# A change to a kernel

A Trainium2 kernel in Tile for eight cores. Each change is traced through the code before it is run; then its result is given, and at the end why.

## The inputs

From the reference program:

~~~python
kernel_name = 'mk_xattn_ffn_d2_seqx_r8_1b7051'
~~~

The reference program's inputs, by name, type and shape, before any split over the cores:

~~~text
x: bfloat16 [4, 512, 128]
ctx_1024: bfloat16 [4, 32, 128]
L0_xattn_Wq: bfloat16 [128, 128]
L0_xattn_bq: bfloat16 [128]
L0_xattn_Wk: bfloat16 [128, 128]
L0_xattn_bk: bfloat16 [128]
L0_xattn_Wv: bfloat16 [128, 128]
L0_xattn_bv: bfloat16 [128]
L0_xattn_Wo: bfloat16 [128, 128]
L0_xattn_bo: bfloat16 [128]
L0_ffn_We: bfloat16 [8, 128, 128]
L0_ffn_be: bfloat16 [8, 128]
L0_ffn_Wg: bfloat16 [128, 8]
L0_ffn_bg: bfloat16 [8]
L1_xattn_conv_w: bfloat16 [4, 128, 128]
L1_xattn_conv_b: bfloat16 [128]
L1_ffn_w_router: bfloat16 [8, 128]
L1_ffn_w1: bfloat16 [8, 128, 176]
L1_ffn_w2: bfloat16 [8, 176, 128]
L1_ffn_w3: bfloat16 [8, 128, 176]
~~~

## The kernel

This version passes the check below. Lines that stand in the diff are not repeated here, as marked.

~~~python
import numpy as np
import concourse.bass as bass
from concourse import mybir
BF = mybir.dt.bfloat16
F32 = mybir.dt.float32
HF = mybir.dt.float16
ALU = mybir.AluOpType
# ... lines 8 to 314 stand in the diff
        nc.sync.dma_start(
            out=out.rearrange("b (h j p) d -> p (b h) j d", h=2, p=128),
            in_=every[:].rearrange("p r (j d) -> p r j d", j=2),
        )
~~~

## The check

Each version is built for the chip and then run in the instruction-level simulator with its race detector on. The run must end, and the outputs must be finite and agree with the reference within bounds. A version can fail by a data race, a semaphore race, a deadlock, NaN or inf, wrong values, a read of memory that it has not written, or a refusal by the build. The simulator fills memory that was never written with NaN and refuses most reads of bytes that still belong to an earlier tile. Tile gives a tile its slot at its first write; tiles of one tag take their slots in the order in which the code first writes them, while other ready work may be reordered; a deadlock over slots is found when the kernel is built.

## Change 1, to the kernel above

~~~diff
--- before.py
+++ after.py
@@ -8,307 +8,370 @@
 ACTF = mybir.ActivationFunctionType
 AX = mybir.AxisListType
 EPS = 1e-5
+STR = [1, 2, 4, 5, 6, 8, 9]
 def input_shard_spec():
     return {
         "x": (("core_a", "core_b"), "hbm", None),
         "ctx_1024": (("core_a", "core_b"), None, None),
     }
 def _tables():
-    b16 = np.float16
     p = np.arange(128)
     eye = np.eye(128, dtype=np.float32)
-    mk = (((p[:, None] // 8) == np.arange(16)[None, :])).astype(np.float32)
-    g = np.arange(4)
     h = np.arange(16)
-    mv = (h[None, None, :] == 4 * g[None, :, None] + (p[:, None, None] // 32)).astype(np.float32)
+    mk = ((p[:, None] // 8) == h[None, :]).astype(np.float32)
+    mv = (h[None, None, :] == 4 * np.arange(4)[None, :, None] + (p[:, None, None] // 32)).astype(np.float32)
     ob = np.repeat(mv, 8, axis=2).reshape(128, 512)
-    c = np.arange(512)
-    ns = np.zeros((128, 512), np.float32)
-    ns[:16] = -((c[None, :] // 32) == h[:, None]).astype(np.float32)
-    base = np.concatenate([eye, -eye, 0.5 * eye, mk, mv.reshape(128, 64), ob, np.ones((128, 128), np.float32), ns], axis=1)
+    base = np.concatenate([eye, mk, ob], axis=1)
+    ns = -((np.arange(512)[None, :] // 32) == h[:, None]).astype(np.float32)
+    lo = np.zeros((128, 14), np.float32)
+    for i, c in enumerate(STR):
+        e = (128 * c) // 176
+        lo[:, i] = (128 * c + p) < 176 * (e + 1)
+        lo[:, 7 + i] = 1 - lo[:, i]
     par = []
     for pid in range(8):
         hh = pid % 2
         s = 8 if hh == 0 else 32
-        t = np.arange(128)
-        sa = (t[:, None] == t[None, :] + s).astype(np.float32)
-        sb = (t[:, None] == t[None, :] + s - 128).astype(np.float32)
+        sa = (p[:, None] == p[None, :] + s).astype(np.float32)
+        sb = (p[:, None] == p[None, :] + s - 128).astype(np.float32)
         e2 = np.zeros((128, 128), np.float32)
+        e1 = np.zeros((128, 128), np.float32)
         if hh == 1:
-            for r in range(32):
-                e2[r, 96 + r] = 1.0
-        e1 = np.zeros((128, 8, 128), np.float32)
-        if hh == 0:
-            for r in range(8):
-                e1[r, pid + 1, 120 + r] = 1.0
-        par.append(np.concatenate([sa, sb, e2, e1.reshape(128, 1024)], axis=1))
-    return base.astype(b16), np.stack(par).astype(b16)
+            e2[np.arange(32), 96 + np.arange(32)] = 1.0
+        else:
+            e1[np.arange(8), 120 + np.arange(8)] = 1.0
+        par.append(np.concatenate([sa, sb, e2, e1, lo], axis=1))
+    return base.astype(np.float16), ns.astype(np.float16), np.stack(par).astype(np.float16)
 def kernel(tc, ins, outs):
     nc = tc.nc
     out = outs[0]
-    base_np, par_np = _tables()
+    base_np, ns_np, par_np = _tables()
     base_d = nc.inline_tensor(base_np, name="cbase")
+    ns_d = nc.inline_tensor(ns_np, name="cnsel")
     par_d = nc.inline_tensor(par_np, name="cpar")
-    NB = base_np.shape[1]
-    NP = par_np.shape[2]
     V, S, T, G = nc.vector, nc.scalar, nc.tensor, nc.gpsimd
     with (
         tc.sbuf_pool(name="cst", bufs=1) as cp,
-        tc.sbuf_pool(name="wk", bufs=2) as wk,
-        tc.psum_pool(name="psa", bufs=5) as psa,
-        tc.psum_pool(name="psb", bufs=3) as psb,
+        tc.psum_pool(name="psa", bufs=2) as psa,
+        tc.psum_pool(name="psb", bufs=2) as psb,
     ):
-        xin = cp.tile([128, 2, 128], BF, name="xin")
-        nc.sync.dma_start(out=xin[:], in_=ins["x"].rearrange("b (j p) d -> p (b j) d", p=128))
-        base = cp.tile([128, NB], HF, name="base")
-        nc.scalar.dma_start(out=base[:], in_=base_d[:, :])
-        ctx = cp.tile([32, 128], BF, name="ctx")
-        nc.sync.dma_start(out=ctx[:], in_=ins["ctx_1024"].rearrange("b k d -> (b k) d"))
-        o = 0
-        eye = base[:, 0:128]
-        neye = base[:, 128:256]
-        heye = base[:, 256:384]
-        mk = base[:, 384:400]
-        mv = base[:, 400:464].rearrange("p (g h) -> p g h", g=4)
-        ob = base[:, 464:976].rearrange("p (g c) -> p g c", g=4)
-        ones = base[0:1, 976:1104]
-        nsel = base[0:16, 1104:1616].rearrange("p (g c) -> p g c", g=4)
-        def ld(eng, name, shape, src):
-            t = cp.tile(shape, BF, name=name)
+        def bankA(j, name, shape, dt=F32):
+            return psa.tile(shape, dt, name=f"{name}{j}", tag=f"A{j}")
+        def bankB(j, name, shape, dt=F32):
+            return psb.tile(shape, dt, name=f"{name}{j}", tag=f"B{j}")
+        def sb(name, shape, dt=HF):
+            return cp.tile(shape, dt, name=name)
+        def ld(name, shape, src, dt=BF, eng=nc.sync):
+            t = cp.tile(shape, dt, name=name)
             eng.dma_start(out=t[:], in_=src)
             return t
-        wk_ = ld(nc.scalar, "Wk", [128, 128], ins["L0_xattn_Wk"][:, :])
-        wq_ = ld(nc.sync, "Wq", [128, 128], ins["L0_xattn_Wq"][:, :])
-        wv_ = ld(nc.scalar, "Wv", [128, 128], ins["L0_xattn_Wv"][:, :])
-        bq = ld(nc.sync, "bq", [128, 1], ins["L0_xattn_bq"].rearrange("(d o) -> d o", o=1))
-        bk = ld(nc.sync, "bk", [128, 1], ins["L0_xattn_bk"].rearrange("(d o) -> d o", o=1))
-        bv = ld(nc.sync, "bv", [1, 128], ins["L0_xattn_bv"].rearrange("(o d) -> o d", o=1))
-        wo_ = ld(nc.sync, "Wo", [128, 128], ins["L0_xattn_Wo"][:, :])
-        bo = ld(nc.sync, "bo", [1, 128], ins["L0_xattn_bo"].rearrange("(o d) -> o d", o=1))
-        wg = ld(nc.sync, "Wg", [128, 8], ins["L0_ffn_Wg"][:, :])
-        bg = ld(nc.sync, "bg", [1, 8], ins["L0_ffn_bg"].rearrange("(o d) -> o d", o=1))
-        we = ld(nc.sync, "We", [128, 8, 128], ins["L0_ffn_We"].rearrange("e d o -> d e o"))
-        be = ld(nc.sync, "be", [8, 128], ins["L0_ffn_be"][:, :])
-        cw = ld(nc.sync, "cw", [128, 4, 128], ins["L1_xattn_conv_w"].rearrange("k d o -> d k o"))
-        cb = ld(nc.sync, "cb", [1, 128], ins["L1_xattn_conv_b"].rearrange("(o d) -> o d", o=1))
-        wr8 = ld(nc.sync, "wr8", [8, 128], ins["L1_ffn_w_router"][:, :])
-        w1 = ld(nc.sync, "w1", [128, 8, 176], ins["L1_ffn_w1"].rearrange("e d h -> d e h"))
+        xin = ld("xin", [128, 2, 128], ins["x"].rearrange("b (j p) d -> p (b j) d", p=128))
+        base = ld("base", [128, 656], base_d[:, :], HF)
+        eye = base[:, 0:128]
+        mk = base[:, 128:144]
+        ob = base[:, 144:656].rearrange("p (g c) -> p g c", g=4)
+        ctx = ld("ctx", [32, 128], ins["ctx_1024"].rearrange("b k d -> (b k) d"))
+        wk_ = ld("Wk", [128, 128], ins["L0_xattn_Wk"][:, :])
+        wq_ = ld("Wq", [128, 128], ins["L0_xattn_Wq"][:, :])
+        nsel_t = ld("nsel", [16, 512], ns_d[:, :], HF)
+        nsel = nsel_t[:].rearrange("p (g c) -> p g c", g=4)
+        wv_ = ld("Wv", [128, 128], ins["L0_xattn_Wv"][:, :])
+        wo_ = ld("Wo", [128, 128], ins["L0_xattn_Wo"][:, :])
+        wg = ld("Wg", [128, 8], ins["L0_ffn_Wg"][:, :])
+        we = ld("We", [128, 8, 128], ins["L0_ffn_We"].rearrange("e d o -> d e o"))
+        cw = ld("cw", [128, 4, 128], ins["L1_xattn_conv_w"].rearrange("k d o -> d k o"))
+        wr8 = ld("wr8", [8, 128], ins["L1_ffn_w_router"][:, :])
+        w1 = ld("w1", [128, 8, 176], ins["L1_ffn_w1"].rearrange("e d h -> d e h"))
+        w3 = ld("w3", [128, 8, 176], ins["L1_ffn_w3"].rearrange("e d h -> d e h"))
+        w2 = ld("w2", [128, 11, 128], ins["L1_ffn_w2"].rearrange("e h d -> (e h) d").rearrange("(c p) d -> p c d", p=128))
         w1f = w1[:].rearrange("p e h -> p (e h)")
-        PADW = 112
-        w3 = cp.tile([128, 9 * 288], BF, name="w3p")
-        G.memset(w3[:], 0.0)
-        w3v = w3[:, PADW:PADW + 8 * 288].rearrange("p (e h) -> p e h", e=8)[:, :, 0:176]
-        nc.sync.dma_start(out=w3v, in_=ins["L1_ffn_w3"].rearrange("e d h -> d e h"))
-        w2 = ld(nc.sync, "w2", [128, 11, 128], ins["L1_ffn_w2"].rearrange("e h d -> (e h) d").rearrange("(c p) d -> p c d", p=128))
+        w3f = w3[:].rearrange("p e h -> p (e h)")
+        def ldrow(name, n, src):
+            return ld(name, [1, n], src, eng=nc.gpsimd)
+        bk = ldrow("bk", 128, ins["L0_xattn_bk"].rearrange("(o d) -> o d", o=1))
+        bq = ldrow("bq", 128, ins["L0_xattn_bq"].rearrange("(o d) -> o d", o=1))
+        bv = ldrow("bv", 128, ins["L0_xattn_bv"].rearrange("(o d) -> o d", o=1))
+        bo = ldrow("bo", 128, ins["L0_xattn_bo"].rearrange("(o d) -> o d", o=1))
+        be = ldrow("be", 1024, ins["L0_ffn_be"].rearrange("e d -> (e d)").rearrange("(o d) -> o d", o=1))
+        bg = ldrow("bg", 8, ins["L0_ffn_bg"].rearrange("(o d) -> o d", o=1))
+        cb = ldrow("cb", 128, ins["L1_xattn_conv_b"].rearrange("(o d) -> o d", o=1))
         pid = nc.gpsimd.partition_id()
-        par = cp.tile([128, NP], HF, name="par")
+        par = sb("par", [128, 526])
         nc.gpsimd.dma_start(out=par[:], in_=par_d[bass.ds(pid, 1), :, :].rearrange("a p c -> p (a c)"))
         sha = par[:, 0:128]
         shb = par[:, 128:256]
         e2 = par[0:32, 256:384]
-        e1 = par[0:8, 384:1408].rearrange("p (r c) -> p r c", r=8)
-        def pbank(pool, name, shape, dt=F32):
-            return pool.tile(shape, dt, name=name, tag="bank")
-        eyeb = cp.tile([32, 32], BF, name="eyeb")
-        V.tensor_copy(eyeb[:], eye[0:32, 0:32])
-        ctp = pbank(psb, "ctp", [128, 32], BF)
-        T.transpose(ctp[:], ctx[:], eyeb[0:32, 0:32])
-        ctxT = cp.tile([128, 4, 32], HF, name="ctxT")
-        V.tensor_copy(ctxT[:], ctp[:].unsqueeze(1).to_broadcast([128, 4, 32]))
-        kp = pbank(psb, "kp", [128, 32])
-        T.matmul(kp[:], lhsT=wk_[:], rhs=ctxT[:, 0, :], start=True, stop=True)
-        kT = cp.tile([128, 32], HF, name="kT")
-        V.tensor_scalar(out=kT[:], in0=kp[:], scalar1=bk[:, 0:1], scalar2=None, op0=ALU.add)
-        kf = cp.tile([128, 16, 32], HF, name="kf")
-        V.tensor_tensor(out=kf[:], in0=kT[:].unsqueeze(1).to_broadcast([128, 16, 32]),
-                        in1=mk.unsqueeze(2).to_broadcast([128, 16, 32]), op=ALU.mult)
-        vp = pbank(psb, "vp", [128, 128])
-        T.matmul(vp[:], lhsT=ctxT[:].rearrange("p a k -> p (a k)"), rhs=wv_[:], start=True, stop=False)
-        T.matmul(vp[:], lhsT=ones[:], rhs=bv[:], start=False, stop=True)
-        vs = cp.tile([128, 128], HF, name="vs")
-        S.copy(vs[:], vp[:])
-        vb = cp.tile([128, 4, 128], HF, name="vb")
-        V.tensor_tensor(out=vb[:], in0=vs[:].unsqueeze(1).to_broadcast([128, 4, 128]), in1=ob, op=ALU.mult)
-        wrp = pbank(psb, "wrp", [128, 8], BF)
-        T.transpose(wrp[:], wr8[:], eyeb[0:8, 0:8])
-        wr = cp.tile([128, 8], HF, name="wr")
-        V.tensor_copy(wr[:], wrp[:])
-        mhalf = cp.tile([128, 1], F32, name="mhalf")
-        G.memset(mhalf[:], -0.5)
-        def layernorm(src, name):
-            st = wk.tile([128, 6], F32, name=name + "st")
+        e1 = par[0:8, 384:512]
+        ptid = nc.tensor.partition_id()
+        ones = sb("ones", [1, 128])
+        V.memset(ones[:], 1.0)
+        epst = sb("epst", [128, 1], F32)
+        V.memset(epst[:], EPS)
+        mhalf = sb("mhalf", [128, 1], F32)
+        V.memset(mhalf[:], -0.5)
+        recv = sb("recv", [8, 9, 128])
+        V.memset(recv[:, 8, :], 0.0)
+        def ln_stats(src, nm):
+            st = sb(nm + "st", [128, 6], F32)
             V.bn_stats(out=st[:], in_=src)
-            mvt = wk.tile([128, 2], F32, name=name + "mv")
+            mvt = sb(nm + "mv", [128, 2], F32)
             V.bn_aggr(out=mvt[:], in_=st[:])
-            rs = wk.tile([128, 1], F32, name=name + "rs")
-            G.tensor_scalar(out=rs[:], in0=mvt[:, 1:2], scalar1=EPS, scalar2=None, op0=ALU.add)
-            G.tensor_tensor(out=rs[:], in0=rs[:], in1=mhalf[:], op=ALU.pow)
-            xn = wk.tile([128, 128], HF, name=name + "xn")
+            return mvt
+        def ln_rstd(mvt, nm, pool=False):
+            rs = sb(nm + "rs", [128, 1], F32)
+            if pool:
+                G.tensor_tensor(out=rs[:], in0=mvt[:, 1:2], in1=epst[:], op=ALU.add)
+                G.tensor_tensor(out=rs[:], in0=rs[:], in1=mhalf[:], op=ALU.pow)
+                return rs
+            lv = sb(nm + "lv", [128, 1], F32)
+            S.activation(lv[:], mvt[:, 1:2], ACTF.Ln, bias=epst[:, 0:1])
+            S.activation(rs[:], lv[:], ACTF.Exp, scale=-0.5)
+            return rs
+        def ln_apply(src, mvt, rs, nm):
+            xn = sb(nm + "xn", [128, 128])
             V.tensor_scalar(out=xn[:], in0=src, scalar1=mvt[:, 0:1], scalar2=rs[:, 0:1], op0=ALU.subtract, op1=ALU.mult)
             return xn
-        def transp(xn, name, dst=None):
-            pt = pbank(psb, name + "pt", [128, 128], HF)
-            T.transpose(pt[:], xn[:], eye[:])
-            if dst is None:
-                t = wk.tile([128, 128], HF, name=name + "T")
-                dst = t[:]
-            V.tensor_copy(dst, pt[:])
-            return dst
+        def transp(j, xn, nm, eng=V):
+            pt = bankB(j, nm + "pt", [128, 128], HF)
+            T.transpose(pt[:], xn[:], eye)
+            t = sb(nm + "T", [128, 128])
+            if eng is V:
+                V.tensor_copy(t[:], pt[:])
+            else:
+                S.copy(t[:], pt[:])
+            return t
+        def kv_setup():
+            ctp = bankB(0, "ctp", [128, 4, 32])
+            T.matmul(ctp[:], lhsT=ctx[:], rhs=eye[0:32, 0:32].unsqueeze(1).to_broadcast([32, 4, 32]), start=True, stop=True)
+            ctxT = sb("ctxT", [128, 128])
+            V.tensor_copy(ctxT[:], ctp[:].rearrange("p a k -> p (a k)"))
+            kp = bankB(0, "kp", [128, 32])
+            T.matmul(kp[:], lhsT=wk_[:], rhs=ctxT[:, 0:32], start=True, stop=False)
+            T.matmul(kp[:], lhsT=bk[:], rhs=ones[:, 0:32], start=False, stop=True)
+            yield
+            kf = sb("kf", [128, 16, 32])
+            V.tensor_tensor(out=kf[:], in0=kp[:].unsqueeze(1).to_broadcast([128, 16, 32]),
+                            in1=mk.unsqueeze(2).to_broadcast([128, 16, 32]), op=ALU.mult)
+            W["kf"] = kf
+            vp = bankB(1, "vp", [128, 128])
+            T.matmul(vp[:], lhsT=ctxT[:], rhs=wv_[:], start=True, stop=False)
+            T.matmul(vp[:], lhsT=ones[:], rhs=bv[:], start=False, stop=True)
+            yield
+            vb = sb("vb", [128, 4, 128])
+            V.tensor_tensor(out=vb[:], in0=vp[:].unsqueeze(1).to_broadcast([128, 4, 128]), in1=ob, op=ALU.mult)
+            W["vb"] = vb
+            yield
+        W = {}
         x2 = [None, None]
         ln3 = [None, None]
-        for j in (1, 0):
+        def weighted(j, nm, yb, w, acc):
+            ye = sb(f"{nm}ye{j}", [128, 8, 128])
+            for e in range(8):
+                src = yb[e // 4][:, e % 4, :]
+                if e % 2 == 0:
+                    S.activation(ye[:, e, :], src, ACTF.Copy, scale=w[:, e:e + 1])
+                else:
+                    V.tensor_scalar(out=ye[:, e, :], in0=src, scalar1=w[:, e:e + 1], scalar2=None, op0=ALU.mult)
+            for e in range(8):
+                T.matmul(acc[:], lhsT=eye, rhs=ye[:, e, :], start=(e == 0), stop=(e == 7))
+        def layer0(j):
             xj = xin[:, j, :]
-            xn = layernorm(xj, f"a{j}")
-            xnT = transp(xn, f"a{j}")
-            qp = pbank(psb, f"qp{j}", [128, 128])
-            T.matmul(qp[:], lhsT=wq_[:], rhs=xnT, start=True, stop=True)
-            qT = wk.tile([128, 128], HF, name=f"qT{j}")
-            V.tensor_scalar(out=qT[:], in0=qp[:], scalar1=bq[:, 0:1], scalar2=None, op0=ALU.add)
-            sp = pbank(psa, f"sp{j}", [128, 16, 32])
+            mvt = ln_stats(xj, f"a{j}")
+            yield
+            rs = ln_rstd(mvt, f"a{j}")
+            xn = ln_apply(xj, mvt, rs, f"a{j}")
+            yield
+            xnT = transp(j, xn, f"a{j}")
+            yield
+            qp = bankB(j, "qp", [128, 128])
+            T.matmul(qp[:], lhsT=bq[:], rhs=ones[:], start=True, stop=False)
+            T.matmul(qp[:], lhsT=wq_[:], rhs=xnT[:], start=False, stop=True)
+            qT = sb(f"qT{j}", [128, 128])
+            S.copy(qT[:], qp[:])
+            yield
+            kf, vb = W["kf"], W["vb"]
+            sp = bankA(j, "sp", [128, 16, 32])
             T.matmul(sp[:].rearrange("p h k -> p (h k)"), lhsT=qT[:], rhs=kf[:].rearrange("p h k -> p (h k)"), start=True, stop=True)
-            m = wk.tile([128, 16], HF, name=f"m{j}")
+            stp = bankA(j, "stp", [128, 4, 128])
+            for g in range(4):
+                T.matmul(stp[:, g, :], lhsT=kf[:, 4 * g:4 * g + 4, :].rearrange("p h k -> p (h k)"), rhs=qT[:], start=(g == 0), stop=False)
+            m = sb(f"m{j}", [128, 16])
             V.tensor_reduce(out=m[:], in_=sp[:], axis=AX.X, op=ALU.max)
-            mtp = pbank(psb, f"mtp{j}", [16, 128], HF)
+            yield
+            mtp = bankB(j, "mtp", [16, 128], HF)
             T.transpose(mtp[:], m[:], eye)
-            mT = wk.tile([16, 128], HF, name=f"mT{j}")
+            mT = sb(f"mT{j}", [16, 128])
             V.tensor_copy(mT[:], mtp[:])
-            stp = pbank(psa, f"stp{j}", [128, 4, 128])
+            yield
             for g in range(4):
-                T.matmul(stp[:, g, :], lhsT=kf[:, 4 * g:4 * g + 4, :].rearrange("p h k -> p (h k)"), rhs=qT[:], start=True, stop=False)
-                T.matmul(stp[:, g, :], lhsT=nsel[:, g, :], rhs=mT[:], start=False, stop=True)
-            pT = wk.tile([128, 4, 128], HF, name=f"pT{j}")
+                T.matmul(stp[:, g, :], lhsT=nsel[:, g, :], rhs=mT[:], start=False, stop=(g == 3))
+            pT = sb(f"pT{j}", [128, 4, 128])
             S.activation(pT[:], stp[:], ACTF.Exp, scale=float(1.0 / np.sqrt(8.0)))
-            nd = pbank(psa, f"nd{j}", [128, 2, 128])
+            yield
+            nd = bankA(j, "nd", [128, 2, 128])
             for g in range(4):
                 T.matmul(nd[:, 1, :], lhsT=ob[:, g, :], rhs=pT[:, g, :], start=(g == 0), stop=(g == 3))
             for g in range(4):
                 T.matmul(nd[:, 0, :], lhsT=vb[:, g, :], rhs=pT[:, g, :], start=(g == 0), stop=(g == 3))
-            rd = wk.tile([128, 128], F32, name=f"rd{j}")
-            V.reciprocal(rd[:], nd[:, 1, :])
-            oT = wk.tile([128, 128], HF, name=f"oT{j}")
+            rl = sb(f"rl{j}", [128, 128], F32)
+            S.activation(rl[:], nd[:, 1, :], ACTF.Ln)
+            rd = sb(f"rd{j}", [128, 128], F32)
+            S.activation(rd[:], rl[:], ACTF.Exp, scale=-1.0)
+            yield
+            oT = sb(f"oT{j}", [128, 128])
             V.tensor_tensor(out=oT[:], in0=nd[:, 0, :], in1=rd[:], op=ALU.mult)
-            ap = pbank(psb, f"ap{j}", [128, 128])
-            T.matmul(ap[:], lhsT=oT[:], rhs=wo_[:], start=True, stop=False)
-            T.matmul(ap[:], lhsT=ones[:], rhs=bo[:], start=False, stop=True)
-            x1 = wk.tile([128, 128], F32, name=f"x1{j}")
+            ap = bankB(j, "ap", [128, 128])
+            T.matmul(ap[:], lhsT=ones[:], rhs=bo[:], start=True, stop=False)
+            T.matmul(ap[:], lhsT=oT[:], rhs=wo_[:], start=False, stop=True)
+            yield
+            x1 = sb(f"x1{j}", [128, 128], F32)
             V.tensor_tensor(out=x1[:], in0=ap[:], in1=xj, op=ALU.add)
-            xn2 = layernorm(x1[:], f"b{j}")
-            xn2T = transp(xn2, f"b{j}")
-            lp = pbank(psb, f"lp{j}", [128, 8])
-            T.matmul(lp[:], lhsT=xn2T, rhs=wg[:], start=True, stop=False)
-            T.matmul(lp[:], lhsT=ones[:], rhs=bg[:], start=False, stop=True)
-            lg = wk.tile([128, 8], F32, name=f"lg{j}")
-            V.tensor_copy(lg[:], lp[:])
-            mx = wk.tile([128, 8], F32, name=f"mx{j}")
-            V.max(mx[:], lg[:])
-            bi = wk.tile([128, 1], F32, name=f"bi{j}")
-            V.tensor_scalar(out=bi[:], in0=mx[:, 0:1], scalar1=mx[:, 1:2], scalar2=-0.5, op0=ALU.add, op1=ALU.mult)
-            th = wk.tile([128, 8], F32, name=f"th{j}")
-            S.activation(th[:], lg[:], ACTF.Tanh, bias=bi[:, 0:1])
-            msk = wk.tile([128, 8], F32, name=f"msk{j}")
-            V.tensor_scalar(out=msk[:], in0=lg[:], scalar1=mx[:, 1:2], scalar2=None, op0=ALU.is_ge)
-            w = wk.tile([128, 8], HF, name=f"w{j}")
-            V.scalar_tensor_tensor(out=w[:], in0=th[:], scalar=1.0, in1=msk[:], op0=ALU.add, op1=ALU.mult)
-            wtp = pbank(psb, f"wtp{j}", [8, 128])
-            T.matmul(wtp[:], lhsT=w[:], rhs=heye[:], start=True, stop=True)
-            wT = wk.tile([8, 128], HF, name=f"wT{j}")
-            S.copy(wT[:], wtp[:])
-            xg = wk.tile([128, 8, 128], HF, name=f"xg{j}")
+            mvt = ln_stats(x1[:], f"b{j}")
+            yield
+            rs = ln_rstd(mvt, f"b{j}")
+            xn2 = ln_apply(x1[:], mvt, rs, f"b{j}")
+            yield
+            xn2T = transp(j, xn2, f"b{j}")
+            yield
+            lp = bankB(j, "lp", [128, 8])
+            T.matmul(lp[:], lhsT=ones[:], rhs=bg[:], start=True, stop=False)
+            T.matmul(lp[:], lhsT=xn2T[:], rhs=wg[:], start=False, stop=True)
+            yb = [bankA(j, f"y{hb}", [128, 4, 128]) for hb in range(2)]
             for hb in range(2):
-                gp = pbank(psa, f"gp{j}{hb}", [128, 4, 128])
-                for e in range(4):
-                    T.matmul(gp[:, e, :], lhsT=w[:, hb * 4 + e:hb * 4 + e + 1].to_broadcast([128, 128]), rhs=heye[:], start=True, stop=True)
-                V.tensor_tensor(out=xg[:, hb * 4:hb * 4 + 4, :], in0=gp[:], in1=xn2T.unsqueeze(1).to_broadcast([128, 4, 128]), op=ALU.mult)
-            yp = pbank(psb, f"yp{j}", [128, 128])
-            T.matmul(yp[:], lhsT=wT[:], rhs=be[:], start=True, stop=False)
-            for e in range(8):
-                T.matmul(yp[:], lhsT=xg[:, e, :], rhs=we[:, e, :], start=False, stop=(e == 7))
-            x2j = wk.tile([128, 128], F32, name=f"x2{j}")
-            V.tensor_tensor(out=x2j[:], in0=yp[:], in1=x1[:], op=ALU.add)
+                T.matmul(yb[hb][:], lhsT=ones[:], rhs=be[:, 512 * hb:512 * hb + 512], start=True, stop=False)
+            for hb in range(2):
+                T.matmul(yb[hb][:], lhsT=xn2T[:], rhs=we[:, 4 * hb:4 * hb + 4, :], start=False, stop=True)
+            mx = sb(f"mx{j}", [128, 8], F32)
+            V.max(mx[:], lp[:])
+            nl = sb(f"nl{j}", [128, 1], F32)
+            V.tensor_scalar(out=nl[:], in0=mx[:, 0:1], scalar1=-1.0, scalar2=None, op0=ALU.mult)
+            ex = sb(f"ex{j}", [128, 8], F32)
+            S.activation(ex[:], lp[:], ACTF.Exp, bias=nl[:, 0:1])
+            msk = sb(f"msk{j}", [128, 8], F32)
+            V.tensor_scalar(out=msk[:], in0=lp[:], scalar1=mx[:, 1:2], scalar2=None, op0=ALU.is_ge)
+            yield
+            w = sb(f"w{j}", [128, 8], F32)
+            sm = sb(f"sm{j}", [128, 1], F32)
+            V.scalar_tensor_tensor(out=w[:], in0=ex[:], scalar=1.0, in1=msk[:], op0=ALU.mult, op1=ALU.mult, accum_out=sm[:])
+            yp = bankB(j, "yp", [128, 128])
+            weighted(j, "a", yb, w, yp)
+            rsm = sb(f"rsm{j}", [128, 1], F32)
+            V.reciprocal(rsm[:], sm[:])
+            yield
+            x2j = sb(f"x2{j}", [128, 128], F32)
+            V.scalar_tensor_tensor(out=x2j[:], in0=yp[:], scalar=rsm[:, 0:1], in1=x1[:], op0=ALU.mult, op1=ALU.add)
             x2[j] = x2j
-            ln3[j] = layernorm(x2j[:], f"c{j}")
-        c3p = pbank(psb, "c3p", [128, 32], HF)
+            mvt = ln_stats(x2j[:], f"c{j}")
+            yield
+            rs = ln_rstd(mvt, f"c{j}")
+            ln3[j] = ln_apply(x2j[:], mvt, rs, f"c{j}")
+            yield
+        def interleave(*gens):
+            gens = list(gens)
+            while gens:
+                for g in list(gens):
+                    try:
+                        next(g)
+                    except StopIteration:
+                        gens.remove(g)
+        interleave(layer0(0), kv_setup(), layer0(1))
+        wrp = bankB(1, "wrp", [128, 8])
+        T.matmul(wrp[:], lhsT=wr8[:], rhs=eye[0:8, 0:8], start=True, stop=True)
+        wr = sb("wr", [128, 8])
+        S.copy(wr[:], wrp[:])
+        w2x = sb("w2x", [128, 14, 128], BF)
+        mlo = sb("mlo", [128, 14], F32)
+        G.tensor_copy(mlo[:], par[:, 512:526])
+        for i, c in enumerate(STR):
+            for k in (0, 7):
+                G.tensor_scalar(out=w2x[:, i + k, :], in0=w2[:, c, :], scalar1=mlo[:, i + k:i + k + 1], scalar2=None, op0=ALU.mult)
+        c3p = bankB(0, "c3p", [128, 32], HF)
         T.transpose(c3p[:], ln3[0][0:32, :], eye[0:32, 0:32])
-        c3T = wk.tile([128, 8, 4], HF, name="c3T")
-        V.tensor_copy(c3T[:].rearrange("p r k -> p (r k)"), c3p[:])
-        cvp = pbank(psb, "cvp", [8, 128])
+        c3T = sb("c3T", [128, 8, 4])
+        S.copy(c3T[:].rearrange("p r k -> p (r k)"), c3p[:])
+        cvp = bankB(0, "cvp", [8, 128])
         T.matmul(cvp[:], lhsT=ones[:, 0:8], rhs=cb[:], start=True, stop=False)
         for k in range(4):
             T.matmul(cvp[:], lhsT=c3T[:, :, k], rhs=cw[:, k, :], start=False, stop=(k == 3))
-        comp = cp.tile([8, 128], HF, name="comp")
+        comp = sb("comp", [8, 128])
         S.copy(comp[:], cvp[:])
-        recv = cp.tile([8, 8, 128], HF, name="recv")
-        with tc.collective(replica_groups=[list(range(8))], shared_outs=[recv[:]], sems=1) as cc:
-            inc = cc.remote_dma_broadcast_einops(recv[:], comp[:], remote_sem=cc.sems[0], repeat="R p f -> S p R f")
-            cc.wait_inc(cc.sems[0], inc, acquire=[recv[:]])
-        x3 = [None, None]
-        xn4T = cp.tile([128, 256], HF, name="xn4T")
-        xg4 = cp.tile([128, 8, 256], HF, name="xg4")
-        for j in (0, 1):
-            shp = pbank(psb, f"shp{j}", [128, 128])
+        rcv = recv[:, 0:8, :]
+        with tc.collective(replica_groups=[list(range(8))], shared_outs=[rcv], sems=1) as cc:
+            inc = cc.remote_dma_broadcast_einops(rcv, comp[:], remote_sem=cc.sems[0], repeat="R p f -> S p R f")
+            cc.wait_inc(cc.sems[0], inc, acquire=[rcv])
+        mine = sb("mine", [128, 2, 128], BF)
+        ces = [(c, e) for e in range(8) for c in range(11) if 176 * e < 128 * (c + 1) and 176 * (e + 1) > 128 * c]
+        def layer1(j):
+            shp = bankB(j, "shp", [128, 128])
             T.matmul(shp[:], lhsT=sha, rhs=ln3[j][:], start=True, stop=False)
             if j == 0:
                 T.matmul(shp[:], lhsT=shb, rhs=ln3[1][:], start=False, stop=True)
             else:
                 T.matmul(shp[:], lhsT=e2, rhs=ctx[:], start=False, stop=False)
-                for r in range(8):
-                    T.matmul(shp[:], lhsT=e1[:, r, :], rhs=recv[:, r, :], start=False, stop=(r == 7))
-            x3j = cp.tile([128, 128], F32, name=f"x3{j}")
-            V.tensor_tensor(out=x3j[:], in0=shp[:], in1=x2[j][:], op=ALU.add)
-            x3[j] = x3j
-            xn4 = layernorm(x3j[:], f"d{j}")
-            xT = transp(xn4, f"d{j}", xn4T[:, 128 * j:128 * j + 128])
-            lp = pbank(psb, f"l4p{j}", [128, 8])
-            T.matmul(lp[:], lhsT=xT, rhs=wr[:], start=True, stop=True)
-            lg = wk.tile([128, 8], F32, name=f"lg4{j}")
-            V.tensor_copy(lg[:], lp[:])
-            mx = wk.tile([128, 8], F32, name=f"mx4{j}")
-            V.max(mx[:], lg[:])
-            df = wk.tile([128, 8], F32, name=f"df4{j}")
-            V.tensor_scalar(out=df[:], in0=lg[:], scalar1=mx[:, 0:1], scalar2=None, op0=ALU.subtract)
-            th = wk.tile([128, 8], F32, name=f"th4{j}")
-            S.activation(th[:], df[:], ACTF.Tanh, scale=0.5)
-            dn = wk.tile([128, 8], F32, name=f"dn4{j}")
-            V.tensor_scalar(out=dn[:], in0=th[:], scalar1=-1.0, scalar2=1.0, op0=ALU.mult, op1=ALU.add)
-            V.reciprocal(dn[:], dn[:])
-            ex = wk.tile([128, 8], F32, name=f"ex4{j}")
-            sm = wk.tile([128, 1], F32, name=f"sm4{j}")
-            V.scalar_tensor_tensor(out=ex[:], in0=th[:], scalar=1.0, in1=dn[:], op0=ALU.add, op1=ALU.mult, accum_out=sm[:])
-            V.reciprocal(sm[:], sm[:])
-            msk = wk.tile([128, 8], F32, name=f"msk4{j}")
-            V.tensor_scalar(out=msk[:], in0=lg[:], scalar1=mx[:, 1:2], scalar2=sm[:, 0:1], op0=ALU.is_ge, op1=ALU.mult)
-            w = wk.tile([128, 8], HF, name=f"w4{j}")
-            V.tensor_tensor(out=w[:], in0=ex[:], in1=msk[:], op=ALU.mult)
-            for hb in range(2):
-                gp = pbank(psa, f"g4p{j}{hb}", [128, 4, 128])
-                for e in range(4):
-                    T.matmul(gp[:, e, :], lhsT=w[:, hb * 4 + e:hb * 4 + e + 1].to_broadcast([128, 128]), rhs=eye[:], start=True, stop=True)
-                V.tensor_tensor(out=xg4[:, hb * 4:hb * 4 + 4, 128 * j:128 * j + 128], in0=gp[:], in1=xT.unsqueeze(1).to_broadcast([128, 4, 128]), op=ALU.mult)
-        sl = cp.tile([128, 11, 256], BF, name="sl")
-        vv = cp.tile([128, 11, 256], BF, name="vv")
-        pairs = [(0, 2), (2, 4), (4, 6), (6, 8), (8, 10), (10, 11)]
-        for (a, b) in pairs:
-            n = b - a
-            hp = pbank(psa, f"h1_{a}", [128, 2, 256])
-            for c in range(a, b):
-                T.matmul(hp[:, c - a, :], lhsT=w1f[:, 128 * c:128 * c + 128], rhs=xn4T[:], start=True, stop=True)
-            S.activation(sl[:, a:b, :], hp[:, 0:n, :], ACTF.Silu)
-        for (a, b) in pairs:
-            n = b - a
-            hp = pbank(psa, f"h3_{a}", [128, 2, 256])
-            for c in range(a, b):
-                es = [e for e in range(8) if 176 * e < 128 * (c + 1) and 176 * (e + 1) > 128 * c]
-                for i, e in enumerate(es):
-                    off = PADW + 288 * e + 128 * c - 176 * e
-                    T.matmul(hp[:, c - a, :], lhsT=w3[:, off:off + 128], rhs=xg4[:, e, :], start=(i == 0), stop=(i == len(es) - 1))
-            V.tensor_tensor(out=vv[:, a:b, :], in0=hp[:, 0:n, :], in1=sl[:, a:b, :], op=ALU.mult)
-        mine = cp.tile([128, 2, 128], BF, name="mine")
-        for j in (0, 1):
-            op = pbank(psb, f"op{j}", [128, 128])
-            for c in range(11):
-                T.matmul(op[:], lhsT=vv[:, c, 128 * j:128 * j + 128], rhs=w2[:, c, :], start=(c == 0), stop=(c == 10))
-            V.tensor_tensor(out=mine[:, j, :], in0=op[:], in1=x3[j][:], op=ALU.add)
-        every = cp.tile([128, 8, 256], BF, name="every")
+                T.matmul(shp[:], lhsT=e1, rhs=recv[:, bass.ds(ptid + 1, 1), :].rearrange("p a d -> p (a d)"), start=False, stop=True)
+            x3 = sb(f"x3{j}", [128, 128], F32)
+            V.tensor_tensor(out=x3[:], in0=shp[:], in1=x2[j][:], op=ALU.add)
+            mvt = ln_stats(x3[:], f"d{j}")
+            yield
+            rs = ln_rstd(mvt, f"d{j}", pool=(j == 1))
+            xn4 = ln_apply(x3[:], mvt, rs, f"d{j}")
+            yield
+            xT = transp(j, xn4, f"d{j}")
+            yield
+            lp = bankB(j, "l4p", [128, 8])
+            T.matmul(lp[:], lhsT=xT[:], rhs=wr[:], start=True, stop=True)
+            sl = sb(f"sl{j}", [128, 11, 128], BF)
+            vv = sb(f"vv{j}", [128, 11, 128], BF)
+            mx = sb(f"mx4{j}", [128, 8], F32)
+            w = sb(f"w4{j}", [128, 8], F32)
+            rsm = sb(f"rsm4{j}", [128, 1], F32)
+            def gating():
+                V.max(mx[:], lp[:])
+                df = sb(f"df4{j}", [128, 8], F32)
+                V.tensor_scalar(out=df[:], in0=lp[:], scalar1=mx[:, 0:1], scalar2=None, op0=ALU.subtract)
+                msk = sb(f"msk4{j}", [128, 8], F32)
+                V.tensor_scalar(out=msk[:], in0=lp[:], scalar1=mx[:, 1:2], scalar2=None, op0=ALU.is_ge)
+                th = sb(f"th4{j}", [128, 8], F32)
+                S.activation(th[:], df[:], ACTF.Tanh, scale=0.5)
+                dn = sb(f"dn4{j}", [128, 8], F32)
+                V.tensor_scalar(out=dn[:], in0=th[:], scalar1=-1.0, scalar2=1.0, op0=ALU.mult, op1=ALU.add)
+                V.reciprocal(dn[:], dn[:])
+                ex = sb(f"ex4{j}", [128, 8], F32)
+                sm = sb(f"sm4{j}", [128, 1], F32)
+                V.scalar_tensor_tensor(out=ex[:], in0=th[:], scalar=1.0, in1=dn[:], op0=ALU.add, op1=ALU.mult, accum_out=sm[:])
+                V.reciprocal(rsm[:], sm[:])
+                V.tensor_tensor(out=w[:], in0=ex[:], in1=msk[:], op=ALU.mult)
+            for gi, (a, b) in enumerate([(0, 4), (4, 8), (8, 11)]):
+                n = b - a
+                h1 = bankA(j, f"h1_{a}", [128, 4, 128])
+                for c in range(a, b):
+                    T.matmul(h1[:, c - a, :], lhsT=w1f[:, 128 * c:128 * c + 128], rhs=xT[:], start=True, stop=True)
+                h3 = bankA(j, f"h3_{a}", [128, 4, 128])
+                for c in range(a, b):
+                    T.matmul(h3[:, c - a, :], lhsT=w3f[:, 128 * c:128 * c + 128], rhs=xT[:], start=True, stop=True)
+                S.activation(sl[:, a:b, :], h1[:, 0:n, :], ACTF.Silu)
+                if gi == 0:
+                    gating()
+                V.tensor_tensor(out=vv[:, a:b, :], in0=h3[:, 0:n, :], in1=sl[:, a:b, :], op=ALU.mult)
+                yield
+            yb = [bankB(j, f"z{hb}", [128, 4, 128]) for hb in range(2)]
+            for e in range(8):
+                cs = [c for (c, ee) in ces if ee == e]
+                for i, c in enumerate(cs):
+                    if c not in STR:
+                        r = w2[:, c, :]
+                    else:
+                        lo = (128 * c) // 176 == e
+                        r = w2x[:, STR.index(c) + (0 if lo else 7), :]
+                    T.matmul(yb[e // 4][:, e % 4, :], lhsT=vv[:, c, :], rhs=r, start=(i == 0), stop=(i == len(cs) - 1))
+            yield
+            op = bankA(j, "op", [128, 128])
+            weighted(j, "b", yb, w, op)
+            yield
+            V.scalar_tensor_tensor(out=mine[:, j, :], in0=op[:], scalar=rsm[:, 0:1], in1=x3[:], op0=ALU.mult, op1=ALU.add)
+            yield
+        interleave(layer1(0), layer1(1))
+        every = sb("every", [128, 8, 256], BF)
         with tc.collective(replica_groups=[list(range(8))], shared_outs=[every[:]], sems=1) as cc:
             inc = cc.remote_dma_broadcast_einops(every[:], mine[:].rearrange("p j d -> p (j d)"), remote_sem=cc.sems[0], repeat="R p f -> S p R f")
             cc.wait_inc(cc.sems[0], inc, acquire=[every[:]])
~~~

### Trace

1. Hunks in the diff's order.
- `_tables`: `base` becomes 656 columns, `ns` its own (16, 512) table, `par` 526 columns, with `e1` cut to one 128-column block and 14 mask columns added.
- Pools: `psa` and `psb` each have `bufs=2`, with tags A0/A1 and B0/B1. `wk` is gone and all SBUF tiles go to `cp`.
- Loads: biases become rows on the gpsimd queue, `w3` is unpadded, and `recv` becomes [8, 9, 128] with a memset slot 8. `ptid` is new.
- Layer norm uses Ln/Exp, or pow on Pool.
- `kv_setup`, `layer0` and `layer1` become generators run by `interleave`.
- Layer 0 experts: matmul first, weighting afterwards. Layer 1: masked `w2x`, `weighted`, and the last scale by `rsm`.
- First collective: target `rcv = recv[:, 0:8, :]`. The second has the same form as before.

2. Tables. 128 + 16 + 512 = 656 matches `ld("base", [128, 656], ...)`, and the slices end at 128, 144 and 656. `par`: 4·128 + 14 = 526, and `par[:, 512:526]` is the mask. `nsel_t` [16, 512] splits into 4 × 128. These close.

3. Does `STR` name every chunk that straddles two experts? Multiples of 176: 176 lies in chunk 1, 352 in 2, 528 in 4, 704 in 5, 880 in 6, 1056 in 8, 1232 in 9. That is exactly `[1, 2, 4, 5, 6, 8, 9]`. Chunk 0 is all expert 0, chunk 3 (384..511) all expert 2, chunk 7 (896..1023) expert 5, chunk 10 expert 7. For e=7, `cs` = [9, 10]; chunk 9 has 1152 // 176 = 6, so the upper mask (index 6+7 = 13) is used. For e=0, `cs` = [0, 1]; chunk 1 uses index 0. Rows masked out contribute zero because `vv` is finite. Closed.

4. PSUM space: two pools, two tags each, two slots each, one bank per tile: 8 banks. The largest tile is [128, 4, 128] or [128, 16, 32] fp32, exactly 2 KiB. It fits.

5. Do the interleaved generators meet `W["kf"]` too early? Round 1 writes `ctp`, `kp`; round 2 sets `kf` and writes `vp`; round 3 sets `vb`. `layer0(0)` reads `W` in its fifth resume. Four yields precede it, so both entries exist.

6. Slots of B0: `ctp`, `kp`, then the transpose of `a0`, which waits only for the copy of `ctp` to `ctxT`; then `qp0`, which waits for `kf`'s read of `kp`. No cycle. A_j: `sp`, `stp`; `nd` needs `sp` released by `tensor_reduce`; `y0` needs `stp` released by Exp; `y1` needs `nd` released by `rl` and `oT`. `h1_0`, `h3_0`, `h1_4`: Silu frees the first, the product into `vv` the second. `z0` and `z1` in B_j need the `d` transpose and `l4p`; `gating()` has already been issued at `gi == 0` and does not wait for either. `op` needs an A slot, freed by the third group. No wait points forward.

7. Does the split accumulation in `stp` lose a partial sum? `start=(g == 0)` clears the bits of the whole bank. For g=1..3 the bits are clear on their own columns, so the first write overwrites; the `nsel` matmuls then find set bits and add. The Trainium skill's PSUM page gives this idiom: the first-matmul flag only on the first matmul in the bank, the others on disjoint columns. The intervening `mtp` transpose is in a B bank, so its clearing does not touch `stp`. Matmuls on the engine start and complete in program order by the TensorE page. This holds while the four are issued in code order; they become ready together on `kf` and `qT`. The `z` groups in one bank each set `start=(i == 0)` only after the earlier group ended, so cleared bits cost nothing.

8. Operand rules. `kf`, `vb`, `x2j`, `mine`: each has one PSUM tensor input, the other in SBUF. Pool operands `mvt`, `epst`, `mhalf`, `w2`, `mlo` are all SBUF. `S.activation(..., ACTF.Copy, scale=w[:, e:e + 1])` takes a per-partition fp32 pointer; `w` is F32. In `weighted`, ScalarE and VectorE read one bank in turn; Tile orders same-bank pairs of different engines, so no collision is left.

9. `T.matmul(yb[hb][:], lhsT=ones[:], rhs=be[:, ...])` has an output viewed [128, 4, 128] and a moving operand [1, 512]. Could the builder refuse unequal ranks? The element counts agree, 512 each, one bank. No printed line shows a rank check, so a small residue stays.

10. Arithmetic of layer 0. Old weights: 0.5·(1 + tanh((2l − m1 − m2)/2)) on the top two, the two-way softmax. New: exp(l − m1)·mask, summed by `accum_out`, and the reciprocal applied at `x2j`. The bias `be` enters before the weighting and is scaled with it. Equal. The sum is at least 1, so the reciprocal is finite. Ln in attention acts on a sum of exponentials whose largest term is near 1, so it is finite too. `bq` and `bk` as K=1 matmuls put bias d on output row d, as the old `[128, 1]` scalars did.

11. Layer 1: `ex` is (1 + th)/(1 − th) = exp(df), `sm` sums all eight, `w` keeps the top two, and `rsm` is applied after the sum. The old order put the weight on the input of `w3`, which is linear, so the result is the same up to rounding. `rsm` and `w` are written in `gating()` before `weighted` reads `w`.

12. `recv[:, bass.ds(ptid + 1, 1), :]`. For cores 0..6 the index is 1..7, filled by the broadcast. For core 7 it is 8, inside 9 slots, and written by `V.memset(recv[:, 8, :], 0.0)`. Odd cores multiply by `e1` = 0, and the bytes are finite, so no NaN. Even core 0 takes slot 1 into rows 120..127, as the old `e1[r, pid + 1, 120 + r]` did. Index register: `ptid` comes from `nc.tensor.partition_id()`, the engine that runs the matmul.

13. Order of that read: `cc.wait_inc(..., acquire=[rcv])` covers slots 0..7 and the memset covers slot 8. A register-held slot may name either, so Tile's tracking has to take the read as overlapping both; the slice comes from the same tile `recv`, so the access is in its history. The remote writes and the memset touch disjoint bytes: slot 8 starts 2048 bytes into each partition's row. The addresses are the same in every core's program. No unordered pair appears in the printed lines.

14. Names: `sb` and `ld` tiles carry distinct names per `j`, and `cp` with `bufs=1` already kept many such tiles alive through the old `ld`. Old loop-shared `wk` tiles become separate tiles, which removes reuse hazards; SBUF growth is tens of KiB, far from the limit.

15. Weighing: no certain fault was found. The riskiest new access is the register-indexed read of `recv`, closed by the ninth-slot memset and `acquire=[rcv]`. Residual risks are the unequal ranks at the `be` matmul and the code-order issue of `stp`'s four first writes. The forecast is a pass.

Verdict before the run: it passes the check (chance of passing: 77 in 100).

### Result

The version deadlocked.

~~~text
concourse.bass_interp.DeadlockException: Deadlock detected!
Tile w1_376 (needed by I-378, InstTensorScalarPtr from kernel.py::255) is waiting for a slot of tag 'w1' (without tag= or offset=, a tile's tag is its name) of pool 'cst' (bufs=1); all of that tag's slots are held by w1_127.
If the tiles on a line above must be live at the same time, raise bufs= for their tag or give some of them another tag.
Core 0, ins I-381, InstActivation from kernel.py::172 deadlocked waiting for instruction I-378, InstTensorScalarPtr from kernel.py::255 to complete in instruction I-381
Core 0, ins I-382, InstTensorScalarPtr from kernel.py::174 deadlocked waiting for instruction I-381, InstActivation from kernel.py::172 to complete in instruction I-382
Core 0, ins I-382, InstTensorScalarPtr from kernel.py::174 deadlocked waiting for instruction I-378, InstTensorScalarPtr from kernel.py::255 to complete in instruction I-382
Core 0, ins I-383, InstActivation from kernel.py::172 deadlocked waiting for instruction I-382, InstTensorScalarPtr from kernel.py::174 to complete in instruction I-383
Core 0, ins I-383, InstActivation from kernel.py::172 deadlocked waiting for instruction I-378, InstTensorScalarPtr from kernel.py::255 to complete in instruction I-383
Core 0, ins I-383, InstActivation from kernel.py::172 deadlocked waiting for instruction I-381, InstActivation from kernel.py::172 to start in instruction I-383
Core 0, ins I-384, InstTensorScalarPtr from kernel.py::174 deadlocked waiting for instruction I-381, InstActivation from kernel.py::172 to complete in instruction I-384
Core 0, ins I-384, InstTensorScalarPtr from kernel.py::174 deadlocked waiting for instruction I-378, InstTensorScalarPtr from kernel.py::255 to complete in instruction I-384
Core 0, ins I-384, InstTensorScalarPtr from concourse/kernel
~~~

## Trying a fix

The message says that w1_376, written by I-378, waits for the only slot of tag `w1` in pool `cst`, held by w1_127. Without `tag=`, a tile's tag is its name. `ld("w1", [128, 8, 176], ...)` makes the first holder; `w = sb(f"w{j}", [128, 8], F32)` gives the same name at j=1. The change moved this tile from `wk` to `cp`, where step 14 wrongly took names as distinct. `w1f` is still read by the `h1` matmuls of `layer1`, which depend on layer 0's result, which needs the new `w` first: a cycle. The printed I-381 to I-384 wait behind I-378; the rest is cut. A repair can give the gating tile its own tag; a second buffer would also duplicate the large one. No other printed `cp` names collide.

~~~diff
--- before.py
+++ after.py
@@ -251,5 +251,5 @@
             V.tensor_scalar(out=msk[:], in0=lp[:], scalar1=mx[:, 1:2], scalar2=None, op0=ALU.is_ge)
             yield
-            w = sb(f"w{j}", [128, 8], F32)
+            w = sb(f"gw{j}", [128, 8], F32)
             sm = sb(f"sm{j}", [128, 1], F32)
             V.scalar_tensor_tensor(out=w[:], in0=ex[:], scalar=1.0, in1=msk[:], op0=ALU.mult, op1=ALU.mult, accum_out=sm[:])
~~~

The names `gw0` and `gw1` occur nowhere else, so the gating weights get their own slots and `w1` stays live for layer 1. The small tile's 32 bytes per partition pose no space risk. The deadlock was found before any simulation, so it may hide a later fault: the register-indexed read of `recv`, the bank-wide `start` in `stp`, or rounding in the late weighting. The traced order supports all three, so a pass is likelier. Chance of passing: 80 in 100.

The patched version passed the check.

The run confirms the cure: with `gw0` and `gw1` as tags of their own, the build orders every instruction and the outputs agree. It does not single out any of the three later risks named in the forecast, and the patched version was not run on a chip. One name changes, no order is added, and nothing of the change is given up. Another name for the tile loaded as `w1` would serve as well.

## Why change 1 failed

The rule that decides the case is the one that the message prints: a tile without `tag=` or `offset=` takes its name as its tag, so equal names in one pool share the slots of one tag. With `bufs=1`, the second tile waits for the first one's last use, whatever the two shapes are. Before the change `w1` in pool `cst` and the gate tile in pool `wk` had the same name but separate slots.

On a chip. The build stops while the instructions are being ordered, so no program exists and nothing reaches a chip.

The trace in hindsight. Step 14 went wrong: "`sb` and `ld` tiles carry distinct names per `j`". The index does separate the two generators, but expanding `f"w{j}"` at j = 1 and comparing it with the literals given to `ld` would have shown the clash. The step also said that old loop-shared `wk` tiles become separate tiles, which removes reuse hazards. The old names already carried `j`, so the two passes of the loop did not share those tags, and merging two pools created a hazard. Its SBUF growth of tens of KiB is false too: `wk` held two buffers for each tag where `cp` holds one, and the printed tiles add up to less than before.

Step 6 found "No wait points forward" after following PSUM tags only, never the SBUF tags. The residues of steps 7 and 9 are not faults that the check shows: the patched version keeps the `be` matmul and the `stp` group unchanged, and it passes.

To carry over. When tiles move into a pool whose tags default to names, expand every f-string name for each index and compare it with all other names in that pool, here `w{j}` at 1 with `w1`. In straight code such as this kernel's, a shared name deadlocks only where more tiles of that name must be live at once than `bufs=` allows.
